# A change to a kernel

A Trainium2 kernel in raw Bass. Each change is traced through the code before it is run; then its result is given, and at the end why.

## The inputs

From the reference program:

~~~python
kernel_name = 'mk_macaron_d1_jaxref_r4_a535d3'
~~~

The reference program's inputs, by name, type and shape:

~~~text
L0_attn_x: float32 [1, 4096, 256]
L0_attn_WQ: float32 [16, 16, 256]
L0_attn_WK: float32 [16, 16, 256]
L0_attn_WV: float32 [16, 16, 256]
L0_attn_WO: float32 [16, 256, 16]
L0_ffn_W_exp: float32 [256, 1024]
L0_ffn_b_exp: float32 [1024]
L0_ffn_up_weights: float32 [10, 512, 2, 2]
L0_ffn_up_bias: float32 [1024]
L0_ffn_down_weights: float32 [10, 512, 2, 2]
L0_ffn_W_con: float32 [1024, 256]
L0_ffn_b_con: float32 [256]
L0_ffn_down_bias: float32 [256]
~~~

## The kernel

This version passes the check below. Parts that the changes do not touch are left out, as marked.

~~~python
import concourse.bass as bass
from concourse import mybir
from contextlib import ExitStack
f32 = mybir.dt.float32
f32r = mybir.dt.float32r
bf16 = mybir.dt.bfloat16
ALU = mybir.AluOpType
ACT = mybir.ActivationFunctionType
AX = mybir.AxisListType
S, D, H, DH = 4096, 256, 16, 16
HID, STAGES = 1024, 10
P = 128
TILE = 512
NT = S // TILE
NB = S // P
BT = TILE // P
DK = D // P
HB = HID // P
INNER = 7
DV = DH + 1
PARTS = 2
GROUPS = 3
NEXT = 64
SC = GROUPS * DH
SM = SC + PARTS
EPS = 1e-5
CH = [(j, c) for j in range(NT - 1, -1, -1) for c in range(j, -1, -1)]
NCH = len(CH)
LAST = {j: max(n for n, (a, _) in enumerate(CH) if a == j) for j in range(NT)}
NMX = NCH * BT
MX0 = [[(CH.index((j, c)), qs) for c in range(j, -1, -1) for qs in range(BT)] for j in range(NT)]
MX0_START = [sum(len(m) for m in MX0[:j]) for j in range(NT)]
H_AHEAD = 6
MX0_ALL = [i for m in MX0 for i in m]
MX0_FIRST = (BT - 1) * BT
SLICE = 4 * 16
LAG = 2
SB_AT, SA_AT = 2, 28
TB_AT, TA_AT = 4, 29
Q32 = 32
def w_offset(s):
    return 32 * (2 ** s - 1)
MX0_ALONE = MX0_START[NT - 2] + MX0_FIRST + 2
UP_BY_POOL, DOWN_BY_POOL = 3, 3
W_LEN = w_offset(INNER)
INNER_DMAS = [min(2 ** (s + 1), P // 2 ** (s + 1)) for s in range(INNER)]
def program(nc, x, w_exp_t, up_w, up_b, down_w, w_con, b_con, down_b, wq, wk, wv, wo, out):
    ctx = ExitStack()
    with ctx:
        def sb(name, shape, dt=f32):
            return ctx.enter_context(nc.sbuf_tensor(name, shape, dt))
        def sem(name):
            return ctx.enter_context(nc.semaphore(name))
        X = sb("X", [P, NB, D])
        OA = sb("OA", [P, NB, D])
        V = sb("V", [P, NB, H, DV])
        KT = sb("KT", [P, S])
        QT = sb("QT", [P, S])
        PG = sb("PG", [P, HB, TILE])
        PB = [[PG[:, 4 * i + 2 * k:4 * i + 2 * k + 2, :] for k in range(2)] for i in range(2)]
        SEL = sb("SEL", [P, Q32])
        VH = sb("VH", [P, NB, DV])
        MU = sb("MU", [P, DK, HID])
        MD = sb("MD", [P, HB, D])
        WQ, WK, WV, WO = (sb(n, [P, DK, D]) for n in ("WQ", "WK", "WV", "WO"))
        XN = sb("XN", [P, BT, D])
        XT = sb("XT", [P, DK, TILE])
        G = PG
# ... lines 69 to 71 left out
        OTS = XT[:, 0, :]
        OS = XN[:, 0, 0:P]
        MASK = sb("MASK", [P, TILE + 3 * P], bf16)
# ... lines 75 to 78 left out
        DU = sb("DU", [P, 3, 4, 4])
        DD = sb("DD", [P, 3, 4, 4])
        UB = sb("UB", [P, HB])
        GB = sb("GB", [P, HB])
        OB = sb("OB", [P, D])
        OB2 = sb("OB2", [P, D])[:, :]
        BNS = sb("BNS", [P, NB, 6])
        LN = sb("LN", [P, 4, NB])
        MEAN = sb("MEAN", [P, NB])
        RSTD = sb("RSTD", [P, NB])
        MXP = sb("MXP", [P, NB, NT])
        NEGM = sb("NEGM", [P, NB // 2])
        MP = sb("MP", [P, 2, PARTS, NB // 2])
        MROW = [sb(f"MROW{i}", [PARTS * NB // 2, P]) for i in range(2)]
        RC = sb("RC", [P, BT])
        PS = ctx.enter_context(nc.psum_tensor("PS", [P, 8 * 512], f32))
        def bank(b, n=512):
            return PS[:, b * 512:b * 512 + n]
        def y_bank(b):
            return bank(6 + b % 2, D)
        TURNS = []
# ... lines 100 to 102 left out
        def turn_bank(kind, i):
            return 2 + TURNS.index((kind, i)) % 2
        def before_in_bank(kind, i):
            n = TURNS.index((kind, i))
            return TURNS[n - 2] if n >= 2 else None
        XT2A = XT2A.rearrange("p a b -> p (a b)").rearrange("p (k t) -> p k t", k=DK)
        CK, CQ, NK, NQ = KT[0:NEXT, :], QT[0:NEXT, :], KT[NEXT:P, :], QT[NEXT:P, :]
# ... lines 110 to 114 left out
        def fold_scratch(t):
            o = W_LEN
            return dict(w=t[:, 0:o], a=[t[:, o:o + 1024], t[:, o + 1024:o + 2048]],
                        xa=t[:, o + 2048:o + 2560], xb=t[:, o + 2560:o + 3072], t=t[:, o + 3072:o + 4096])
        FU, FD = fold_scratch(oa), fold_scratch(vv)
        BW = D + 1
        WE = g_[:, 0:HB * BW].rearrange("p (b d) -> p b d", b=HB)
        WC = MD
        T0 = oa[:, 0:HB * BW].rearrange("p (b d) -> p b d", b=HB)
        T1 = oa[:, HB * BW:2 * HB * BW].rearrange("p (b d) -> p b d", b=HB)
        TT = oa[:, W_LEN + 1024:W_LEN + 1024 + HB * BW].rearrange("p (b d) -> p b d", b=HB)
        AT = oa[:, NB * D - 1024:NB * D]
        def wc_block(b):
            return WC[:, b, :]
        scratch = {n: nc.dram_tensor(f"{n}_parts", [PARTS, H * DH, S], f32).ap() for n in "qk"}
# ... lines 130 to 158 left out
        o_rc, o_ev, out_done = sem("o_rc"), sem("o_ev"), sem("out_done")
        passed = [sem(f"passed_{e}") for e in ("pool", "dve", "pe", "sp")]
        FREE_Y, FREE_H, FREE_QK, FREE_V, FREE_MX, FREE_O, FREE_PB = 2, 4, 4, 2, 2, 1, 2
        def seq_f(t):
            return 2 * t - 1 if t else 0
        def seq_p(t):
            return 2 * t + 2 if t < NT - 1 else 2 * NT - 1
        def seq_w(t):
            return 2 * NT + 2 * t
        def seq_f2(t):
            return 2 * NT + 2 * t + 1
        def y_w(t):
            return NT + 2 * t - 1
        def y_f2(t):
            return NT + 2 * t + 2
        Y_W0, Y_LAST = NT, 3 * NT - 1
        def mx0_beside(t):
            late = [(t - 2, i) for i in range(MX0_FIRST, len(MX0[t - 2]))] if t >= 2 else []
            if t == NT:
                late = late[0:2]
            soon = [(t - 1, i) for i in range(min(MX0_FIRST, len(MX0[t - 1])))] if 1 <= t < NT else []
            return late, soon
        x_v = x.rearrange("(t b p) d -> t p b d", p=P, b=BT)
        out_v = out.rearrange("(t b p) d -> t p b d", p=P, b=BT)
        def tile_blocks(t):
            return bass.ds(t * BT, BT) if not isinstance(t, int) else slice(t * BT, (t + 1) * BT)
        def block_at(t, b):
            return bass.ds(t * BT + b, 1) if not isinstance(t, int) else slice(t * BT + b, t * BT + b + 1)
        def inner_product(eng, F, link, loaded):
            cur = F["a"][1]
# ... lines 189 to 196 left out
                def over_o(t):
                    return t.rearrange("p (b c) -> p b c", b=HB).unsqueeze(2).to_broadcast([P, HB, 2, n])
# ... lines 199 to 205 left out
        A_FINAL = (INNER - 1) % 2
        def mix_steps(down):
            order = (9, 8, 7) if down else (7, 8, 9)
            wt = DD if down else DU
            for k, s in enumerate(order):
                t = 2 ** (s - INNER)
                for b in range(HB):
                    bit = (b // t) & 1
                    pb = (b // (2 * t)) * t + b % t
                    ia, ib = (bit, 2 + bit) if down else (2 * bit, 2 * bit + 1)
                    yield k, b, b & ~t, b | t, wt[:, s - INNER, pb, ia:ia + 1], wt[:, s - INNER, pb, ib:ib + 1]
        def mix_src(down, k, b):
            if k == 0 and down:
                return wc_block(b)
            w = D if down else BW
            return (T0, T1)[k % 2][:, b, 0:w]
        def mix_dst(down, k, b):
            w = D if down else BW
            return (T1, T0)[k % 2][:, b, 0:w]
        def o_bank(j, c0=0, n=512):
            return PS[:, (6 + j % 2) * 512 + c0:(6 + j % 2) * 512 + c0 + n]
        TURNED = PS[0:PARTS * NB // 2, 6 * 512 + 256:6 * 512 + 256 + P]
        def slot(h, s):
            return (h, s) if s < NCH else (h + 1, s - NCH)
        def tiles_ending(n):
            return [j for j in range(NT) if LAST[j] == n]
        def chain(h, s):
            hh, n = (h, s - 2) if s >= 2 else (h - 1, s - 2 + NCH)
            return [(hh, j) for j in tiles_ending(n)]
# ... lines 235 to 249 left out
        def _(sp):
# ... lines 251 to 265 left out
                    sp.wait_ge(in_down[INNER - 1], 16 * INNER_DMAS[INNER - 1])
            for b, d in ((b_con, OB[:, :]), (down_b, OB2)):
                sp.dma_start(d, b.rearrange("(o d) -> o d", o=1).to_broadcast([P, D])).then_inc(in_bias, 16)
            for d, w in ((WQ, wq), (WK, wk), (WV, wv), (WO, wo)):
                sp.dma_start(d[:, :, :], w.rearrange("(k p) n -> p k n", p=P)).then_inc(in_proj, 16)
            def load_slice(kt, qt, h, j, sig):
                ts = slice(j * TILE, (j + 1) * TILE)
                hs = bass.ds(h * DH, DH) if not isinstance(h, int) else slice(h * DH, (h + 1) * DH)
                def part(name, p0, n, rep):
                    s = scratch[name][p0:p0 + n, hs, ts]
                    return s.to_broadcast([rep, DH, TILE]) if rep > 1 else s
                for dst, name, r0, p0, n, rep in (
                        (kt, "k", 0, 0, 2, 1), (kt, "k", 2, 0, 1, 1),
                        (qt, "q", 0, 0, 1, 2), (qt, "q", 2, 1, 1, 1)):
                    g = max(n, rep)
                    if dst is not None:
                        sp.dma_start(dst[r0 * DH:(r0 + g) * DH, ts], part(name, p0, n, rep)).then_inc(sig, 16)
            for t in range(NT):
                for w in range(4):
                    sp.wait_ge(parts_done, t * 4 + w + 1 + FREE_QK)
                    dst = scratch["q" if w < 2 else "k"][:, (w % 2) * P:(w % 2 + 1) * P, t * TILE:(t + 1) * TILE]
                    sp.dma_start(dst.rearrange("a p t -> p a t"), SP3[w][:, :, :]
                                 ).then_inc(parts_out[w], 16)
                for w in range(4):
                    sp.wait_ge(parts_out[w], 16 * (t + 2))
                if t == 0:
                    sp.wait_ge(att_init, 1)
                load_slice(NK, NQ, 0, t, ld_nxt[t])
                load_slice(CK, CQ, 0, t, ld_cur[t])
                if t:
                    sp.wait_ge(mx_ps, MX0_START[t])
                    load_slice(None, NQ, 1, t - 1, ld_nxt[t - 1])
            def load_m(i, g):
                sp.wait_ge(mt_ev, i + 1)
                half = NB // 2
                c0 = (1 - g) * (S // 2)
                sp.dma_start(CQ[SC:SM, c0:c0 + S // 2].rearrange("p (b t) -> p b t", b=half), MROW[g][:, :]
                             ).then_inc(m_ld[g], 16)
            for c in range(NT - 1, -1, -1):
                sp.wait_ge(mx_ps, MX0_START[NT - 1] + BT * (NT - c))
                if c == 0:
                    load_m(0, 0)
                load_slice(NK, None, 1, c, ld_nxt[c])
            load_slice(None, NQ, 1, NT - 1, ld_nxt[NT - 1])
            def head_loads(h, more):
                for j in range(NT - 1, -1, -1):
                    sp.wait_ge(st_ps[1], h * NCH + LAST[j] + 1)
                    sp.sem_inc(passed[3], 1)
                    load_slice(CK, CQ, h + 1, j, ld_cur[j])
                    if more:
                        sp.wait_ge(mx_ps, (h + 1) * NMX + BT * LAST[j] + BT)
                        sp.sem_inc(passed[3], 1)
                        load_slice(NK, NQ, h + 2, j, ld_nxt[j])
                    if j == NT - 1:
                        load_m(2 * h + 1, 1)
                    if j == 3:
                        load_m(2 * h + 2, 0)
            with sp.Fori(0, H - 2) as h:
                head_loads(h, True)
            head_loads(H - 2, False)
            load_m(2 * H - 1, 1)
            with sp.Fori(0, NT - 1) as t:
                sp.wait_ge(y_ev, y_f2(t) * BT + BT + FREE_Y)
                sp.dma_start(out.rearrange("(b p) d -> p b d", p=P)[:, bass.ds(t * BT, BT), :],
                             X[:, bass.ds(t * BT, BT), :]).then_inc(out_done, 16)
            sp.wait_ge(y_ev, 3 * NT * BT + FREE_Y)
            sp.dma_start(out.rearrange("(b p) d -> p b d", p=P)[:, NB - BT:NB, :], X[:, NB - BT:NB, :]
                         ).then_inc(out_done, 16)
            sp.wait_ge(out_done, 16 * NT)
            for g in range(2):
                sp.wait_ge(m_ld[g], 16 * H)
        @block.gpsimd
        def _(pool):
            seq = [0]
            def link(ins):
                seq[0] += 1
                ins.then_inc(pool_seq, 1)
                pool.wait_ge(pool_seq, seq[0])
            inner_weights(nc.gpsimd, up_w, FU["w"], UP_BY_POOL, in_up[UP_BY_POOL])
            link(nc.gpsimd.memset(ident[:, :], 0.0))
            nc.gpsimd.affine_select(out=ident[:, :], in_=ident[:, :], compare_op=ALU.not_equal, fill=1.0, base=0,
                                    pattern=[[-1, P]], channel_multiplier=1).then_inc(const_rdy, 1)
            link(nc.gpsimd.memset(MASK[:, :], 0.0))
            nc.gpsimd.affine_select(out=MASK[:, :], in_=MASK[:, :], compare_op=ALU.is_ge, fill=-1e30, base=3 * P,
                                    pattern=[[-1, TILE + 3 * P]], channel_multiplier=1).then_inc(const_rdy, 1)
            pool.wait_ge(const_rdy, 2)
            link(nc.gpsimd.tensor_tensor(SEL[:, :], ident[:, 0:Q32], ident[:, Q32:2 * Q32], ALU.add))
            link(nc.gpsimd.tensor_tensor(SEL[:, :], SEL[:, :], ident[:, 2 * Q32:3 * Q32], ALU.add))
            nc.gpsimd.tensor_tensor(SEL[:, :], SEL[:, :], ident[:, 3 * Q32:4 * Q32], ALU.add).then_inc(const_rdy, 1)
            link(nc.gpsimd.memset(FD["a"][1][:, 0:HB], 1.0))
            for s in range(DOWN_BY_POOL):
                inner_weights(nc.gpsimd, down_w, FD["w"], s, in_down[s])
            pool.wait_ge(beta_rdy, 1)
            inner_product(nc.gpsimd, FD, link, in_down)
            pool.sem_inc(a_down, 1)
            def add_bias(t, n):
                pool.wait_ge(xn_rdy, n + 1)
                nc.gpsimd.tensor_tensor(X[:, tile_blocks(t), :], X[:, tile_blocks(t), :],
                                        OB[:, :].unsqueeze(1).to_broadcast([P, BT, D]), ALU.add).then_inc(xb_rdy, 1)
            pool.wait_ge(md_ps, 4)
            nc.gpsimd.memset(CK[NEXT // 2:NEXT, :], 1.0).then_inc(att_init, 1)
            pool.wait_ge(att_init, 1)
            pool.wait_ge(ob_rdy, 1)
            for t in range(NT):
                add_bias(t, seq_f(t))
            def copy_v(h, j, done):
                pool.wait_ge(pv_done, done + FREE_PB)
                pool.sem_inc(passed[0], 1)
                hs = slice(h, h + 1) if isinstance(h, int) else bass.ds(h, 1)
                nc.gpsimd.tensor_copy(VH[:, j * BT:(j + 1) * BT, :],
                                      V[:, j * BT:(j + 1) * BT, hs, :].rearrange("p b o v -> p b (o v)")
                                      ).then_inc(vh_rdy, 1)
            def head_masks(h, more):
                for j in range(NT - 1, -1, -1):
                    n = CH.index((j, j))
                    for half in range(2):
                        pool.wait_ge(exp_done[half], h * NCH + n + 2)
                        pool.sem_inc(passed[0], 1)
                        for k in range(2):
                            kb = 2 * half + k
                            c0 = kb * P if j else 0
                            tri = PB[n % 2][half][:, k, c0:(kb + 1) * P]
                            nc.gpsimd.affine_select(out=tri, in_=tri, compare_op=ALU.is_ge, fill=0.0, base=c0 - kb * P,
                                                    pattern=[[1, (kb + 1) * P - c0]], channel_multiplier=-1
                                                    ).then_inc(masked[half], 1)
                    if j == NT - 1:
                        copy_v(h, 0, h * NCH)
                    elif more:
                        copy_v(h + 1, j + 1, h * NCH + LAST[j + 1] + 1)
            pool.wait_ge(v_ev, NT * BT + FREE_V)
            for j in range(NT - 1, 0, -1):
                nc.gpsimd.tensor_copy(VH[:, j * BT:(j + 1) * BT, :],
                                      V[:, j * BT:(j + 1) * BT, 0, :]).then_inc(vh_rdy, 1)
            with pool.Fori(0, H - 1) as h:
                head_masks(h, True)
            head_masks(H - 1, False)
            with pool.Fori(0, NT) as t:
                add_bias(t, t + 2 * NT)
        @block.scalar
        def _(act):
            act.sem_inc(gelu_done, FREE_H)
            act.sem_inc(v_ev, FREE_V)
            for b in range(HB):
                act.wait_ge(fold_ps, b + 1)
                nc.scalar.activation(T0[:, b, :], bank(b, BW), ACT.Copy).then_inc(fold_ev, 1)
            act.wait_ge(in_d, 48)
            act.wait_ge(fold_ev, HB)
            def std(k, cols):
                act.wait_ge(var_rdy, k + 1)
                nc.scalar.activation(LN[:, 3, cols], LN[:, 2, cols], ACT.Sqrt).then_inc(std_rdy, 1)
            def mix_a_side(down, stages):
                for k, b, ia, ib, wa, wb in mix_steps(down):
                    if k not in stages:
                        continue
                    if b == 0 and (k or down):
                        act.wait_ge(mix_v, HB * (k + 3 * down))
                    nc.scalar.activation(TT[:, b, 0:D if down else BW], mix_src(down, k, ia), ACT.Copy,
                                         scale=wa).then_inc(mix_a, 1)
            std(0, slice(0, 2 * BT))
            mix_a_side(0, range(3))
            for i in range(4):
                act.wait_ge(mu_ps, i + 1)
                nc.scalar.activation(MU[:, i // 2, (i % 2) * 512:(i % 2 + 1) * 512], bank(2 + i), ACT.Copy
                                     ).then_inc(mu_ev, 1)
            def gelus(n, y, blocks=range(HB)):
                act.wait_ge(y_ps, y * BT + 1)
                for b in blocks:
                    act.wait_ge(h_ps, n * HB + b + 1)
                    src = bank(turn_bank("h", n * HB + b) if isinstance(n, int) and n < NT else 2 + b % 4)
                    nc.scalar.activation(G[:, b, :], src, ACT.Gelu, bias=GB[:, b:b + 1]
                                         ).then_inc(gelu_done, 1)
            act.wait_ge(gb_rdy, 1)
            def take_md():
                for i in range(2):
                    act.wait_ge(at_ps, i + 1)
                    nc.scalar.activation(AT[:, i * 512:(i + 1) * 512], bank(6 + i), ACT.Copy).then_inc(at_ev, 1)
                for i in range(4):
                    act.wait_ge(md_ps, i + 1)
                    nc.scalar.activation(MD[:, 2 * i:2 * i + 2, :].rearrange("p a b -> p (a b)"), bank(5 + i % 3), ACT.Copy,
                                         scale=0.5).then_inc(md_ev, 1)
            def high_parts(t):
                for w in range(4):
                    act.wait_ge(parts_out[w], t * 16 + 16)
                    act.wait_ge(qk_ps, t * 4 + w + 1)
                    nc.scalar.activation(SP3[w][:, 0, :].bitcast(f32r), bank(turn_bank("qk", t * 4 + w)), ACT.Copy).then_inc(hi_done, 1)
            def take_v(t):
                for b in range(BT):
                    act.wait_ge(v_ps, t * BT + b + 1)
                    nc.scalar.activation(V[:, t * BT + b, :, 0:DH],
                                         y_bank(b).rearrange("p (h v) -> p h v", v=DH), ACT.Copy
                                         ).then_inc(v_ev, 1)
            for t in range(NT + 1):
                if t == NT:
                    std(t + 1, slice(0, BT))
                if t == 0:
                    act.wait_ge(in_wc, 16)
                    for k in range(3):
                        gelus(0, 0, (2 * k, 2 * k + 1))
                        mix_a_side(1, (k,))
                elif t < NT:
                    gelus(t, t, (0, 1))
                    std(t + 1, slice(0, BT))
                    gelus(t, t, range(2, H_AHEAD))
                if t:
                    high_parts(t - 1)
                if t < NT:
                    gelus(t, t, range(H_AHEAD, HB))
                if t == 0:
                    take_md()
                    std(1, slice(0, NB - 2 * BT))
                if t:
                    take_v(t - 1)
            act.sem_inc(exp_done[0], 1)
            act.sem_inc(exp_done[1], 1)
            def exps(h, n):
                j, c = CH[n]
                act.wait_ge(pv_done, h * NCH + n + 1)
                for half in range(2):
                    q0 = 2 * P if (j == c and half and j) else 0
                    act.wait_ge(st_ps[half], h * NCH + n + 1)
                    nc.scalar.activation(
                        PB[n % 2][half][:, :, q0:TILE],
                        PS[:, half * 1024:half * 1024 + 1024].rearrange("p (k q) -> p k q", k=2)[:, :, q0:TILE],
                        ACT.Exp, scale=1.0 / DH ** 0.5).then_inc(exp_done[half], 1)
            def take_sums(h, j):
                act.wait_ge(pv_done, h * NCH + LAST[j] + 1 + FREE_PB)
                act.wait_ge(os_ps, h * NT + (NT - 1 - j) + 1)
                nc.scalar.activation(OTS[:, :], o_bank(j), ACT.Copy).then_inc(ot_ev, 1)
            exps(0, 0)
            exps(0, 1)
            def turn(h, more):
                for s in range(LAG, NCH + LAG):
                    if s < NCH or more:
                        exps(*slot(h, s))
                    for j in tiles_ending(s - 1):
                        take_sums(h, j)
            with act.Fori(0, H - 1) as h:
                turn(h, True)
            turn(H - 1, False)
            def o_rows(t):
                if not isinstance(t, int):
                    act.wait_ge(tr_ps, seq_w(t - 1) + 1)
                nc.scalar.activation(XN2B[:, :, :], OA[:, tile_blocks(t), :], ACT.Copy).then_inc(or_rdy, 1)
            act.wait_ge(o_ev, H * NT + FREE_O)
            o_rows(0)
            std(NT + 2, slice(0, BT))
            with act.Fori(0, NT - 1) as t:
                o_rows(t + 1)
                gelus(t + NT, y_f2(t) - 1)
                std(t + NT + 3, slice(0, BT))
            gelus(2 * NT - 1, Y_LAST)
        @block.vector
        def _(dve):
            seq = [0]
            def link(ins):
                seq[0] += 1
                ins.then_inc(dve_seq, 1)
                dve.wait_ge(dve_seq, seq[0])
            dve.sem_inc(y_ev, FREE_Y)
            dve.sem_inc(parts_done, FREE_QK)
            dve.sem_inc(mx_red, FREE_MX)
            dve.sem_inc(o_ev, FREE_O)
            dve.sem_inc(os_ev, 1)
            nc.vector.memset(MXP[:, :, :], -3e38)
            nc.vector.memset(FU["a"][1][:, 0:HB], 1.0)
            dve.wait_ge(const_rdy, 1)
            nc.vector.tensor_copy(identb[:, :], ident[:, :])
            for s in range(INNER):
                v = ident[:, :].rearrange("p (h b l) -> p h b l", b=2, l=2 ** s)[:, :, 1, :]
                last = nc.vector.tensor_reduce(beta[:, s:s + 1], v, AX.XY, ALU.add)
            link(last)
            nc.vector.tensor_scalar(nbeta[:, :], beta[:, :], -1.0, 1.0, ALU.mult, ALU.add).then_inc(beta_rdy, 1)
            dve.wait_ge(beta_rdy, 1)
            inner_product(nc.vector, FU, link, in_up)
            dve.sem_inc(a_up, 1)
            def stats(t, b):
                nc.vector.bn_stats(BNS[:, block_at(t, b), :].rearrange("p o s -> p (o s)"),
                                   X[:, block_at(t, b), :].rearrange("p o d -> p (o d)")).then_inc(bns_done, 1)
            def first_stats(t):
                dve.wait_ge(x_in[t], 16)
                for b in range(BT):
                    stats(t, b)
            for t in range(2):
                first_stats(t)
            def finish_stats(k, cols, w, done, before_std=()):
                def step(ins, n):
                    ins.then_inc(ln_step, 1)
                    dve.wait_ge(ln_step, 5 * k + n)
                L = [LN[:, i, 0:w] for i in range(4)]
                me, mo = BNS[:, cols, 1], BNS[:, cols, 4]
                ve, vo = BNS[:, cols, 2], BNS[:, cols, 5]
                dve.wait_ge(bns_done, done)
                nc.vector.tensor_tensor(L[0], me, mo, ALU.add)
                step(nc.vector.tensor_tensor(L[1], me, mo, ALU.subtract), 1)
# ... lines 560 to 568 left out
            def normalize(dst, t, before):
                if before is not None:
                    dve.wait_ge(tr_ps, before)
                for b in range(BT):
                    last = nc.vector.tensor_scalar(
                        dst[:, b, :], X[:, block_at(t, b), :].rearrange("p o d -> p (o d)"),
                        MEAN[:, block_at(t, b)], RSTD[:, block_at(t, b)], ALU.subtract, ALU.mult)
                last.then_inc(xn_rdy, 1)
            def mix_v_side(down):
                for i, (k, b, ia, ib, wa, wb) in enumerate(mix_steps(down)):
                    if b == 0 and (k or down):
                        dve.wait_ge(mix_v, HB * (k + 3 * down))
                    dve.wait_ge(mix_a, HB * 3 * down + i + 1)
                    nc.vector.scalar_tensor_tensor(mix_dst(down, k, b), mix_src(down, k, ib), wb,
                                                   TT[:, b, 0:D if down else BW], ALU.mult, ALU.add
                                                   ).then_inc(mix_v, 1)
# ... lines 585 to 591 left out
            def take_transposed(dst, seq):
                dve.wait_ge(tr_ps, seq + 1)
                for k in range(DK):
                    last = nc.vector.tensor_copy(dst[:, k, :], bank(k))
                last.then_inc(xt_rdy, 1)
            def residual_block(t, y, b, beside=()):
                for item in beside:
                    maximum0(*item)
                dve.wait_ge(y_ps, y * BT + b + 2)
                xb = X[:, block_at(t, b), :].rearrange("p o d -> p (o d)")
                nc.vector.tensor_tensor(xb, y_bank(b), xb, ALU.add).then_inc(y_ev, 1)
            def residual_stats(t, y):
                for b in range(BT):
                    dve.wait_ge(y_ev, y * BT + b + 1 + FREE_Y)
                    stats(t, b)
            def low_parts(t):
                for w in range(4):
                    u = t * 4 + w
                    dve.wait_ge(hi_done, u + 1)
                    nc.vector.tensor_tensor(SP3[w][:, 1, :].bitcast(f32r), bank(turn_bank("qk", u)), SP3[w][:, 0, :],
                                            ALU.subtract).then_inc(parts_done, 1)
            def maximum0(j, i):
                n, qs = MX0[j][i]
                maximum(MX0_START[j] + i, n, qs)
# ... lines 616 to 620 left out
                    w = (qs + 1) * P
                    s = bank(4 + qs % 2, w)
                    dve.sem_inc(passed[1], 1)
                    nc.vector.tensor_tensor_reduce(out=s, in0=s, in1=MASK[:, 3 * P - qs * P:3 * P - qs * P + w],
                                                   scale=1.0, scalar=-3e38, op0=ALU.add, op1=ALU.max,
                                                   accum_out=dst).then_inc(mx_red, 1)
                else:
                    nc.vector.tensor_reduce(dst, bank(4 + qs % 2), AX.X, ALU.max).then_inc(mx_red, 1)
            take_transposed(XT, seq_f(0))
            dve.wait_ge(in_bias, 32)
            link(nc.vector.tensor_tensor(OB[:, :], OB[:, :], OB2[:, :], ALU.add))
            nc.vector.tensor_scalar(OB[:, :], OB[:, :], 0.5, None, ALU.mult).then_inc(ob_rdy, 1)
            for t in range(NT + 1):
                late, soon = mx0_beside(t)
                if t == 0:
                    dve.wait_ge(mu_ps, 4)
                    dve.wait_ge(gb_rdy, 1)
                    dve.wait_ge(in_wc, 16)
                    mix_v_side(1)
                else:
                    finish_stats(t + 1, slice((t - 1) * BT, t * BT), BT, NB + t * BT, late[0:4])
                    normalize(XN2A, t - 1, seq_p(t - 2) + 1 if t > 1 else None)
                for item in late[4:8]:
                    maximum0(*item)
                if t:
                    take_transposed(XT2A, seq_p(t - 1))
                for item in late[8:]:
                    maximum0(*item)
                if t:
                    low_parts(t - 1)
                if t + 1 < NT:
                    normalize(XN, t + 1, seq_f(t) + 1)
                if t == 0:
                    for i in range(2, NT):
                        first_stats(i)
                if t + 1 < NT:
                    take_transposed(XT, seq_f(t + 1))
                if t == 0:
                    finish_stats(1, slice(2 * BT, NB), NB - 2 * BT, NB)
                    dve.wait_ge(at_ps, 2)
                    nc.vector.memset(V[:, :, :, DH:DV], 1.0)
                if t < NT:
                    dve.wait_ge(xb_rdy, t + 1)
                    for b in range(BT):
                        residual_block(t, t, b, soon[BT * (b - 1):BT * b] if b else ())
                    residual_stats(t, t)
            for seq in range(MX0_ALONE, NMX):
                n, qs = MX0_ALL[seq]
                maximum(seq, n, qs)
            dve.wait_ge(v_ev, NT * BT + FREE_V)
            nc.vector.memset(PS[:, 6 * 512:8 * 512], 0.0).then_inc(att_init, 1)
            def split_step(g, grp, k):
                i = 2 * g + grp
                nb = NB // 2
                r = NEGM[:, :]
                mp = [MP[:, grp, a, :] for a in range(PARTS)]
                if k == 0:
                    ready = (LAST[4] + 1) * BT if grp == 0 and not isinstance(g, int) else NMX
                    dve.wait_ge(mx_red, g * NMX + ready + FREE_MX)
                    ins = nc.vector.tensor_reduce(r, MXP[:, (1 - grp) * nb:(2 - grp) * nb, :], AX.X, ALU.max,
                                                  negate=True)
                else:
                    dve.wait_ge(m_step, i * 2 + k)
                    if k == 1:
                        ins = nc.vector.tensor_copy(mp[0].bitcast(f32r), r)
                    else:
                        ins = nc.vector.tensor_tensor(mp[1].bitcast(f32r), r, mp[0], ALU.subtract)
                ins.then_inc(m_step if k < 2 else m_rdy, 1)
            def take_rows(i, grp):
                dve.wait_ge(mt_ps, i + 1)
                nc.vector.tensor_copy(MROW[grp][:, :], TURNED).then_inc(mt_ev, 1)
            def take_added(h, j):
                q = h * NT + (NT - 1 - j)
                dve.wait_ge(os_ps, q + 2)
                nc.vector.tensor_copy(OS[:, :], o_bank(j, 0, P)).then_inc(os_ev, 1)
            def take_o(h, j):
                q = h * NT + (NT - 1 - j)
                O = o_bank(j, P, P).rearrange("p (b v) -> p b v", v=Q32)
                dve.wait_ge(ot_ps, q + 1)
                dve.wait_ge(o_ev, q + FREE_O)
                nc.vector.reciprocal(RC[:, :], O[:, :, DH]).then_inc(o_rc, 1)
                dve.wait_ge(o_rc, q + 1)
                hs = slice(h * DH, (h + 1) * DH) if isinstance(h, int) else bass.ds(h * DH, DH)
                nc.vector.tensor_tensor(OA[:, j * BT:(j + 1) * BT, hs], O[:, :, 0:DH],
                                        RC[:, :].unsqueeze(2).to_broadcast([P, BT, DH]), ALU.mult).then_inc(o_ev, 1)
            for k in range(3):
                split_step(0, 0, k)
            take_rows(0, 0)
            def head_maximum(g, n, qs):
                maximum(g * NMX + n * BT + qs, n, qs)
            def turn(h, more):
                for s in range(LAG, NCH + LAG):
                    done = chain(h, s)
                    for qs in range(BT):
                        if more:
                            head_maximum(h + 1, s - LAG, qs)
                        if qs == 1:
                            for d in done:
                                take_added(*d)
                        if qs == 3:
                            for d in done:
                                take_o(*d)
                        if 0 <= BT * (s - SB_AT) + qs < 3:
                            split_step(h, 1, BT * (s - SB_AT) + qs)
                        if more and 0 <= BT * (s - SA_AT) + qs < 3:
                            split_step(h + 1, 0, BT * (s - SA_AT) + qs)
                    if more and s == TA_AT:
                        take_rows(2 * h + 2, 0)
                    if s == TB_AT:
                        take_rows(2 * h + 1, 1)
            with dve.Fori(0, H - 1) as h:
                turn(h, True)
            turn(H - 1, False)
            def projected(t, y):
                for b in range(BT):
                    residual_block(t, y, b)
                residual_stats(t, y)
                finish_stats(t + NT + 2, tile_blocks(t), BT, 2 * NB + t * BT + BT)
            take_transposed(XT2B, seq_w(0))
            projected(0, Y_W0)
            normalize(XN, 0, None)
            take_transposed(XT, seq_f2(0))
            with dve.Fori(0, NT - 1) as t:
                take_transposed(XT2B, seq_w(t + 1))
                projected(t + 1, y_w(t + 1))
                normalize(XN, t + 1, seq_f2(t) + 1)
                dve.wait_ge(xb_rdy, t + NT + 1)
                for b in range(BT - 1):
                    residual_block(t, y_f2(t), b)
                take_transposed(XT, seq_f2(t + 1))
                residual_block(t, y_f2(t), BT - 1)
            dve.wait_ge(xb_rdy, 2 * NT)
            for b in range(BT):
                residual_block(NT - 1, Y_LAST, b)
        @block.tensor
        def _(pe):
            mm = nc.tensor.matmul
            pe.sem_inc(y_ps, 1)
            pe.sem_inc(pv_done, FREE_PB)
            pe.sem_inc(os_ps, 1)
            pe.wait_ge(a_up, 1)
            pe.wait_ge(in_we, 16)
            AU, AD = FU["a"][A_FINAL], FD["a"][A_FINAL]
            for b in range(HB):
                mm(bank(b, BW), AU[:, b * P:(b + 1) * P], WE[:, b, :], start=True, stop=True).then_inc(fold_ps, 1)
            pe.wait_ge(fold_ev, HB)
            def transposes(src, src_rdy, n, seq):
                pe.wait_ge(src_rdy, n + 1)
                if not (isinstance(seq, int) and seq == 0):
                    pe.wait_ge(xt_rdy, seq)
                for k in range(DK):
                    for b in range(BT):
                        last = nc.tensor.transpose(PS[:, k * 512 + b * P:k * 512 + (b + 1) * P],
                                                   src[:, b, k * P:(k + 1) * P], ident[:, :])
                last.then_inc(tr_ps, 1)
            def turn_free(kind, i):
                before = before_in_bank(kind, i)
                if before and before[0] == "h":
                    pe.wait_ge(gelu_done, before[1] + 1 + FREE_H)
                elif before:
                    pe.wait_ge(parts_done, before[1] + 1 + FREE_QK)
            def fold_down():
                pe.wait_ge(a_down, 1)
                for i in range(2):
                    for k in range(4):
                        b = 4 * i + k
                        last = nc.tensor.transpose(PS[:, (6 + i) * 512 + k * P:(6 + i) * 512 + (k + 1) * P],
                                                   AD[:, b * P:(b + 1) * P], ident[:, :])
# ... lines 789 to 799 left out
            def up_block(b, dst, beside=()):
                for k in range(DK):
                    last = mm(dst, MU[:, k, b * P:(b + 1) * P], XT[:, k, :],
                              start=(k == 0), stop=(k == DK - 1))
                    if k < DK - 1:
                        for item in beside:
                            maximum0(*item)
                last.then_inc(h_ps, 1)
            def y_block(b, lhs, rhs, nk, beside=()):
                for k in range(nk):
                    last = mm(y_bank(b), lhs[:, k, b * P:(b + 1) * P], rhs[:, k, :],
                              start=(k == 0), stop=(k == nk - 1))
                    if k % 2:
                        for item in beside[k // 2:k // 2 + 1]:
                            maximum0(*item)
                last.then_inc(y_ps, 1)
            def maximum0(j, i):
                seq = MX0_START[j] + i
                if i == 0:
                    pe.wait_ge(ld_nxt[j], SLICE)
                pe.wait_ge(mx_red, seq + 1)
                maximum(seq, *MX0[j][i])
            def maximum(seq, n, qs):
                j, c = CH[n]
                w = (qs + 1) * P if j == c else TILE
                mm(bank(4 + qs % 2, w), NQ[0:SC, (BT * j + qs) * P:(BT * j + qs + 1) * P].bitcast(f32r),
                   NK[0:SC, c * TILE:c * TILE + w].bitcast(f32r), start=True, stop=True).then_inc(mx_ps, 1)
# ... lines 827 to 834 left out
            for t in range(NT + 1):
                late, soon = mx0_beside(t)
                if t < NT:
                    pe.wait_ge(xt_rdy, seq_f(t) + 1)
                    for b in range(H_AHEAD):
                        if t and b == H_AHEAD - 2:
                            transposes(XN2A, xn_rdy, seq_p(t - 1), seq_p(t - 1))
                        turn_free("h", t * HB + b)
# ... lines 843 to 878 left out
                if t < NT:
# ... lines 880 to 882 left out
                    for b in range(BT):
                        if b < 2 and t:
                            pe.wait_ge(v_ev, (t - 1) * BT + b + 3 + FREE_V)
                        else:
                            pe.wait_ge(y_ev, t * BT + b + 1)
                        y_block(b, G, MD, HB, soon[BT * (b - 1):BT * b] if b else ())
            pe.wait_ge(parts_done, 4 * NT + FREE_QK)
            for seq in range(MX0_ALONE, NMX):
                n, qs = MX0_ALL[seq]
                if seq == MX0_START[NT - 1]:
# ... lines 893 to 898 left out
            def scores(h, n, half):
                j, c = CH[n]
                if half == 0 and j == NT - 1:
                    pe.wait_ge(ld_cur[c], h * SLICE + SLICE)
                if half == 0 and n == 0:
                    pe.wait_ge(m_ld[0], h * 16 + 16)
                if half == 0 and n == LAST[4] + 1:
                    pe.wait_ge(m_ld[1], h * 16 + 16)
                q0 = 2 * P if (j == c and half and j) else 0
                pe.wait_ge(exp_done[half], h * NCH + n + 1)
                for k in range(2):
                    kb = c * BT + 2 * half + k
                    last = mm(PS[:, (2 * half + k) * 512 + q0:(2 * half + k + 1) * 512], CK[0:SM, kb * P:(kb + 1) * P].bitcast(f32r),
                              CQ[0:SM, j * TILE + q0:(j + 1) * TILE].bitcast(f32r), start=True, stop=True)
                last.then_inc(st_ps[half], 1)
            def values(h, n, part):
                j, c = CH[n]
                if j == c:
                    q = h * NT + (NT - 1 - j)
                    if part == 0 and not (isinstance(h, int) and h == 0 and n == 0):
                        pe.wait_ge(o_ev, q - 1 + FREE_O)
                    if part == 0 and j == 6:
                        pe.wait_ge(mt_ev, 2 * h + 2)
                    if part == 0 and j == 2 and not (isinstance(h, int) and h == H - 1):
                        pe.wait_ge(mt_ev, 2 * h + 3)
                    for half in (range(2) if j == 0 else (part,)):
                        pe.wait_ge(masked[half], 2 * q + 2)
                elif part == 0:
                    pe.wait_ge(exp_done[1], h * NCH + n + 2)
                if n < NT and part == 0:
                    pe.wait_ge(vh_rdy, h * NT + n + 1)
                for kb in range(BT):
                    first = kb * P if (j == c and j) else 0
                    q0, q1 = max(first, part * TILE // 2), (part + 1) * TILE // 2
                    if q0 < q1:
                        last = mm(o_bank(j, q0, q1 - q0)[kb * Q32:kb * Q32 + DV, :], VH[:, c * BT + kb, :],
                                  PB[n % 2][kb // 2][:, kb % 2, q0:q1], start=(j == c and q0 == first),
                                  stop=(c == 0), skip_group_check=True)
                if part:
                    last.then_inc(pv_done, 1)
            def add_tiles(h, j):
                q = h * NT + (NT - 1 - j)
                pe.wait_ge(ot_ev, q + 1)
                pe.wait_ge(o_ev, q + FREE_O)
                for b in range(BT):
                    last = mm(o_bank(j, 0, P)[b * Q32:(b + 1) * Q32, :], SEL[:, :], OTS[:, b * P:(b + 1) * P],
                              start=True, stop=True, skip_group_check=True)
                last.then_inc(os_ps, 1)
            def turn_sums(h, j):
                q = h * NT + (NT - 1 - j)
                pe.wait_ge(os_ev, q + 2)
                nc.tensor.transpose(o_bank(j, P, P), OS[:, :], ident[:, :]).then_inc(ot_ps, 1)
            def head_maximum(g, n, qs):
                j, c = CH[n]
                if qs == 0 and j == NT - 1:
                    pe.wait_ge(ld_nxt[c], g * SLICE + SLICE)
                pe.wait_ge(mx_red, g * NMX + n * BT + qs + 1)
                maximum(g * NMX + n * BT + qs, n, qs)
            def rows(i, grp, evacuated):
                if evacuated is not None:
                    pe.wait_ge(o_ev, evacuated)
                pe.wait_ge(m_rdy, i + 1)
                pe.sem_inc(passed[2], 1)
                nc.tensor.transpose(TURNED, MP[:, grp, :, :].rearrange("p a b -> p (a b)"), ident[:, :]).then_inc(mt_ps, 1)
            def turn(h, more):
                for s in range(LAG, NCH + LAG):
                    hs, n = slot(h, s)
                    ahead = s < NCH or more
                    done = chain(h, s)
                    if more:
                        head_maximum(h + 1, s - LAG, 0)
                    if ahead:
                        scores(hs, n, 0)
                    if more:
                        head_maximum(h + 1, s - LAG, 1)
                    for d in done:
                        add_tiles(*d)
                    if s <= NCH or more:
                        values(*slot(h, s - 1), 0)
                    if more:
                        head_maximum(h + 1, s - LAG, 2)
                    if ahead:
                        scores(hs, n, 1)
                    if more:
                        head_maximum(h + 1, s - LAG, 3)
                    for d in done:
                        turn_sums(*d)
                    if s <= NCH or more:
                        values(*slot(h, s - 1), 1)
                    if more and s == TA_AT:
                        rows(2 * h + 2, 0, h * NT + 4 + FREE_O)
                    if s == TB_AT:
                        rows(2 * h + 1, 1, h * NT + FREE_O)
            rows(0, 0, None)
            scores(0, 0, 0)
            scores(0, 0, 1)
            scores(0, 1, 0)
            scores(0, 1, 1)
            values(0, 0, 0)
            values(0, 0, 1)
            with pe.Fori(0, H - 1) as h:
                turn(h, True)
            turn(H - 1, False)
            def y_blocks(y, blocks, lhs, rhs, nk):
                for b in blocks:
                    pe.wait_ge(y_ev, y * BT + b + 1)
                    y_block(b, lhs, rhs, nk)
            def up2(t, ahead):
                pe.wait_ge(xt_rdy, seq_f2(t) + 1)
                for b in range(HB):
                    if b == 6 and ahead:
                        transposes(XN2B, or_rdy, t + 1, seq_w(t + 1))
                    pe.wait_ge(gelu_done, (t + NT) * HB + b + 1)
                    up_block(b, bank(2 + b % 4))
            transposes(XN2B, or_rdy, 0, seq_w(0))
            pe.wait_ge(xt_rdy, seq_w(0) + 1)
            y_blocks(Y_W0, range(BT), XT2B, WO, DK)
            transposes(XN, xn_rdy, 2 * NT, seq_f2(0))
            with pe.Fori(0, NT - 1) as t:
                up2(t, True)
                pe.wait_ge(xt_rdy, seq_w(t + 1) + 1)
                y_blocks(y_w(t + 1), range(BT), XT2B, WO, DK)
                pe.wait_ge(gelu_done, (t + NT) * HB + HB + FREE_H)
                y_blocks(y_f2(t), range(BT - 1), G, MD, HB)
                transposes(XN, xn_rdy, t + 2 * NT + 1, seq_f2(t + 1))
                y_blocks(y_f2(t), range(BT - 1, BT), G, MD, HB)
            up2(NT - 1, False)
            pe.wait_ge(gelu_done, 2 * NT * HB + FREE_H)
            y_blocks(Y_LAST, range(BT), G, MD, HB)
def kernel(L0_attn_x, L0_attn_WQ, L0_attn_WK, L0_attn_WV, L0_attn_WO, L0_ffn_W_exp, L0_ffn_b_exp,
           L0_ffn_up_weights, L0_ffn_up_bias, L0_ffn_down_weights, L0_ffn_W_con, L0_ffn_b_con, L0_ffn_down_bias):
    import numpy as np
    import concourse.bacc as bacc
    from concourse.bass_utils import run_bass_kernel_spmd
    def heads_last(w):
        return np.asarray(w).transpose(2, 0, 1).reshape(D, H * DH)
    arrays = {
        "x": np.asarray(L0_attn_x).reshape(S, D),
        "w_exp_t": np.concatenate([np.asarray(L0_ffn_W_exp).T, np.asarray(L0_ffn_b_exp)[:, None]], axis=1),
        "up_w": np.asarray(L0_ffn_up_weights).reshape(STAGES, HID // 2, 4),
        "up_b": np.asarray(L0_ffn_up_bias).reshape(HB, P).T,
        "down_w": np.asarray(L0_ffn_down_weights).reshape(STAGES, HID // 2, 4),
        "w_con": L0_ffn_W_con,
        "b_con": L0_ffn_b_con,
        "down_b": L0_ffn_down_bias,
        "wq": heads_last(L0_attn_WQ),
        "wk": heads_last(L0_attn_WK),
        "wv": heads_last(L0_attn_WV),
        "wo": np.asarray(L0_attn_WO).transpose(0, 2, 1).reshape(H * DH, D),
    }
    arrays = {n: np.ascontiguousarray(a) for n, a in arrays.items()}
    nc = bacc.Bacc("TRN2", target_bir_lowering=False, num_devices=1)
    ins = [nc.dram_tensor(n, a.shape, f32, kind="ExternalInput").ap() for n, a in arrays.items()]
    out = nc.dram_tensor("out", (S, D), f32, kind="ExternalOutput").ap()
    program(nc, *ins, out)
    r = run_bass_kernel_spmd(nc, [arrays], core_ids=[0])
    return r.results[0]["out"].reshape(1, S, D)
~~~

## The check

Each version is built for the chip and then run in the instruction-level simulator with its race detector on. The run must end, and the outputs must be finite and agree with the reference within bounds. A version can fail by a data race, a semaphore race, a deadlock, NaN or inf, wrong values, a read of memory that it has not written, or a refusal by the build. The simulator fills memory that was never written with NaN and refuses most reads of bytes that still belong to an earlier tile.

## Change 1, to the kernel above

~~~diff
--- before.py
+++ after.py
@@ -320,7 +320,7 @@
                         load_m(2 * h + 1, 1)
                     if j == 3:
                         load_m(2 * h + 2, 0)
-            with sp.Fori(0, H - 2) as h:
+            for h in range(H - 2):
                 head_loads(h, True)
             head_loads(H - 2, False)
             load_m(2 * H - 1, 1)
@@ -396,7 +396,7 @@
             for j in range(NT - 1, 0, -1):
                 nc.gpsimd.tensor_copy(VH[:, j * BT:(j + 1) * BT, :],
                                       V[:, j * BT:(j + 1) * BT, 0, :]).then_inc(vh_rdy, 1)
-            with pool.Fori(0, H - 1) as h:
+            for h in range(H - 1):
                 head_masks(h, True)
             head_masks(H - 1, False)
             with pool.Fori(0, NT) as t:
@@ -499,7 +499,7 @@
                         exps(*slot(h, s))
                     for j in tiles_ending(s - 1):
                         take_sums(h, j)
-            with act.Fori(0, H - 1) as h:
+            for h in range(H - 1):
                 turn(h, True)
             turn(H - 1, False)
             def o_rows(t):
@@ -728,7 +728,7 @@
                         take_rows(2 * h + 2, 0)
                     if s == TB_AT:
                         take_rows(2 * h + 1, 1)
-            with dve.Fori(0, H - 1) as h:
+            for h in range(H - 1):
                 turn(h, True)
             turn(H - 1, False)
             def projected(t, y):
@@ -996,7 +996,7 @@
             scores(0, 1, 1)
             values(0, 0, 0)
             values(0, 0, 1)
-            with pe.Fori(0, H - 1) as h:
+            for h in range(H - 1):
                 turn(h, True)
             turn(H - 1, False)
             def y_blocks(y, blocks, lhs, rhs, nk):
~~~

### Trace

1. Hunks, in order.
 - Hunk 1, SP: `head_loads(h, True)` for h = 0..13 is emitted with Python integers. It touches KT/QT slices, `ld_cur`, `ld_nxt`, `m_ld`, `st_ps`, `mx_ps`.
 - Hunk 2, Pool: `head_masks(h, True)` for h = 0..14. It touches PB, VH, V, `exp_done`, `masked`, `pv_done`, `vh_rdy`.
 - Hunk 3, ScalarE: `turn(h, True)`, with PB, OTS, banks 0 to 3 and 6/7, `exp_done`, `ot_ev`.
 - Hunk 4, VectorE: `turn(h, True)`, with MXP, NEGM, MP, MROW, OS, OA, `mx_red`, `m_step`, `m_rdy`, `mt_ev`, `o_ev`.
 - Hunk 5, TensorE: `turn(h, True)`, with all banks, `mx_ps`, `st_ps`, `pv_done`, `os_ps`, `ot_ps`, `mt_ps`.
 The trip counts stay the same; only the type of `h` changes. The question is therefore which lines depend on that type.

2. SP. `hs = bass.ds(h * DH, DH) if not isinstance(h, int) else slice(...)`: for h+1 = 1 both forms name rows 16..31, and for h+2 = 15 rows 240..255. `st_ps[1]` waits for h*36 + LAST[j] + 1. First trip, j=7: 8. Last trip, h=13: 476. These are the values the register form would compute. `load_m(2 * h + 1, 1)` waits for `mt_ev` 2h+2 in either form. This hunk alters no address or count.

3. Pool. `hs = slice(h, h + 1) if isinstance(h, int) else bass.ds(h, 1)`: both keep one head dimension, so the `"p b o v -> p b (o v)"` rearrange still has its four dimensions. `copy_v(h + 1, j + 1, ...)` reaches h+1 = 15 at most, inside H = 16. This closes.

4. ScalarE. `exps` and `take_sums` hold no type test. `slot(h, s)` gives (h+1, s-36) for s = 36, 37, so head 15 is the last one reached. This closes.

5. TensorE. `values` has `not (isinstance(h, int) and h == 0 and n == 0)`. Does an integer head 0 now lose the `o_ev` wait? In `turn(0, True)` the call is `values(*slot(0, s - 1), ...)` with s-1 from 1; n = 0 appears only as (1, 0), so no wait is lost. The other test, `h == H - 1` at j == 2, would need head 15, whose j = 2 chunks come only in `turn(H - 1, False)`, as before. From h = 14 only (15, 0) and (15, 1) are reached, both j = 7. This closes.

6. VectorE, `split_step`: `ready = (LAST[4] + 1) * BT if grp == 0 and not isinstance(g, int) else NMX`. CH runs j=7 at n 0..7, j=6 at 8..14, j=5 at 15..20, j=4 at 21..25, so LAST[4] = 25, the early value is 104, and NMX = 36*4 = 144. The call in `turn` is `split_step(h + 1, 0, BT * (s - SA_AT) + qs)`. With a register `h`, g was not an int and `ready` was 104. With integer `h`, g = h+1 is an int and `ready` becomes 144. Who supplies that count, and when?

7. First trip, h = 0, s = 28, qs = 0. The wait is `dve.wait_ge(mx_red, g * NMX + ready + FREE_MX)` = 144 + 144 + 2 = 290. `mx_red` has 2 from `sem_inc`, 144 from head 0, and from this turn `head_maximum(1, s-2, qs)` for s = 2..27 (26*4 = 104) plus one at s = 28: total 251. The old threshold was 144 + 104 + 2 = 250, met by 251. The new one is short by 39.

8. Can another engine add the 39? The printed `.then_inc(mx_red, 1)` lines are all in VectorE's `maximum`; its opening lines are left out and the rest shows one increment per call. The 39 missing calls, (1, 26, 1) to (1, 35, 3), follow this wait in VectorE's own stream. The Trainium skill describes each engine as having its own instruction stream and program counter, synchronizing through semaphores, so nothing behind the wait can run ahead of it. VectorE waits for its own later work.

9. The others stop too. TensorE's `head_maximum(1, 26, 3)` waits for `mx_red` 144 + 104 + 3 + 1 = 252, above 251. ScalarE, Pool and SP then run out of `st_ps`, `exp_done` and `mx_ps`.

10. Remaining `split_step` calls. `split_step(0, 0, k)` before the turns already took 144 with head 0 complete: 146 is met. `split_step(h, 1, ...)` at s = 2 has grp 1 and uses 144 in both forms: for h = 0 again 146, met. Only the group 0 call inside `turn` changed.

11. Weighing. Hunks 1, 2, 3 and 5 keep their values. Hunk 4 switches a type-keyed threshold from 250 to 290 in the first turn, a self-wait met on every schedule. The printed ordering up to that point is unchanged, so no race is expected ahead of it. The forecast is a deadlock at s = 28 of head 0's turn.

Verdict before the run: it deadlocks (chance of passing: 2 in 100).

### Result

The version deadlocked.

~~~text
DeadlockException: Deadlock detected!
simulate(): machine quiescent with 43 timeline(s) still parked — deadlock:
  core 0 I-16340: parked on SemWait { wait: SyncWait { sync_type: semaphore, id: 195, ant_name: Some("mx_red"), wait_mode: sem_ge_imm, wait_value: Some(252), wait_reg: None }, receive_overhead_ns: 29 }
  core 0 I-2001: parked on SemWait { wait: SyncWait { sync_type: semaphore, id: 188, ant_name: Some("exp_done0"), wait_mode: sem_ge_imm, wait_value: Some(32), wait_reg: None }, receive_overhead_ns: 8 }
  core 0 I-373: parked on SemWait { wait: SyncWait { sync_type: semaphore, id: 187, ant_name: Some("st_ps1"), wait_mode: sem_ge_imm, wait_value: Some(30), wait_reg: None }, receive_overhead_ns: 0 }
[cut]
~~~

## Trying a fix

Steps 6 to 9 found it. The message's `mx_red` wait for 252 is TensorE's in `head_maximum(1, 26, 3)`; VectorE's own 290 lies in the cut part or is not shown. `split_step` needs 104 for every later head's group 0, and 144 for head 0.

~~~diff
--- before.py
+++ after.py
@@ -676,5 +676,5 @@
                 mp = [MP[:, grp, a, :] for a in range(PARTS)]
                 if k == 0:
-                    ready = (LAST[4] + 1) * BT if grp == 0 and not isinstance(g, int) else NMX
+                    ready = (LAST[4] + 1) * BT if grp == 0 and g > 0 else NMX
                     dve.wait_ge(mx_red, g * NMX + ready + FREE_MX)
                     ins = nc.vector.tensor_reduce(r, MXP[:, (1 - grp) * nb:(2 - grp) * nb, :], AX.X, ALU.max,
~~~

The first in-loop group 0 wait becomes 144 + 104 + 2 = 250 against 251 already counted, and it still covers chunks 0 to 25, which fill the MXP blocks it reads. Head 0 keeps 144, since its maxima run from j = 0 upward. The other printed type tests keep their outcomes. The remaining risk is a type test in a left-out line, or a race after s = 28 that the deadlock hid; both look small. Chance of passing: 93 in 100.

The patched version passed the check.

The passing run confirms that the five unrolled loops work together once `ready` follows the head number; it was not made on a chip. No hunk was run alone, so none is proven by itself. The patch cures the fault: `g > 0` restores the early wait for heads 1 to 15, leaves head 0 at `NMX`, and gives up neither an overlap nor any part of the change.

## Why change 1 failed

The deciding rule is that a wait cannot be met by increments behind it in the same stream. It follows from the code and from the separate instruction stream that the Trainium skill's overview gives each engine, so a chip would hang as well (not run). Before the change the register `h` made `isinstance(g, int)` false in every in-loop call that the loop emitted for group 0, while the setup call passed a literal 0.

The trace in hindsight. Steps 6 to 8 decided it: the threshold is raised above what VectorE has issued, and the missing increments lie behind the wait.

Step 5 is false in "From h = 14 only (15, 0) and (15, 1) are reached": for `values`, the largest s-1 is 36, so only (15, 0) is reached; (15, 1) is reached by `scores`. The conclusion there stands.

Step 9's last sentence is false in its list of semaphores. TensorE stops before `values(0, 27, 1)`, so `pv_done` stands at 2 + 27 = 29, and ScalarE's `exps(0, 29)` stops first at its `pv_done` wait for 30. SP stops at `st_ps1` for 30, Pool at `exp_done0` for 32, and none of the three stops at `mx_ps`. That they all stop is right.

Step 8 rested partly on the left-out opening of `maximum`; the printed 252 fits one increment per call. The patched version settles that the other unrolled loops, with their integer `h`, do not fail the check when run together.

To carry over. When a register loop is unrolled into a Python loop, find every `isinstance(..., int)` test its index or an offset of it reaches, and recompute what depends on it: the addresses, whether a wait is still emitted, and each semaphore threshold. For such a wait, count only the increments the same engine has issued before it, plus those other engines can still supply.
